# A change to a kernel

A Trainium2 kernel in raw Bass. Each change is traced through the code before it is run; then its result is given, and at the end why.

## The inputs

From the reference program:

~~~python
kernel_name = 'mk_conv_preact_d2_conv_nchw192_10dd82'
~~~

The reference program's inputs, by name, type and shape:

~~~text
x: float32 [4, 192, 64, 64]
L0_conv_gn_gamma: float32 [192]
L0_conv_gn_beta: float32 [192]
L0_conv_in_proj_w: float32 [768, 192]
L0_conv_conv1d_w: float32 [384, 4]
L0_conv_conv1d_b: float32 [384]
L0_conv_x_proj_w: float32 [44, 384]
L0_conv_dt_proj_w: float32 [384, 12]
L0_conv_dt_proj_b: float32 [384]
L0_conv_A_log: float32 [384, 16]
L0_conv_Dskip: float32 [384]
L0_conv_le_w: float32 [384, 1, 3, 3]
L0_conv_out_proj_w: float32 [192, 384]
L0_conv_proj_out_w: float32 [192, 192]
L1_conv_w_qkv: float32 [576, 192]
L1_conv_b_qkv: float32 [576]
L1_conv_w_dw: float32 [576, 1, 3, 3]
L1_conv_b_dw: float32 [576]
L1_conv_w_proj: float32 [192, 192]
L1_conv_b_proj: float32 [192]
L1_conv_temperature: float32 [4, 1, 1]
~~~

## The kernel

This version passes the check below. Parts that the changes do not touch are left out, as marked.

~~~python
from contextlib import ExitStack
import concourse.bass as bass
import numpy as np
from concourse import mybir
F32 = mybir.dt.float32
F16 = mybir.dt.float16
ALU = mybir.AluOpType
ACT = mybir.ActivationFunctionType
ds = bass.ds
C = 192
H = W = 64
L = H * W
CB = 96
NCB = C // CB
DIN = 2 * C
DB = DIN // 128
NST = 16
DTR = 12
GROUP = C // 32
HEADS = 4
HD = C // HEADS
BANK = 512
NCH = L // BANK
ROWS = BANK // W
TC = 1024
NTC = L // TC
# ... lines 27 to 29 left out
VROW = 64
# ... lines 31 to 33 left out
        self.sem, self.n = sem, 0
    def on(self, ins, by=1):
# ... lines 36 to 42 left out
class Phase:
    def __init__(self, nc, name):
        self.nc, self.name, self.ctx, self.sems = nc, f"{name}{nc.next_id()}", ExitStack(), []
    def __enter__(self):
        self.ctx.__enter__()
        return self
    def __exit__(self, *e):
        if e[0] is None:
            end_phase(self.nc, self.sems)
        return self.ctx.__exit__(*e)
    def sb(self, name, shape, dt=F32):
        return self.ctx.enter_context(self.nc.sbuf_tensor(f"{self.name}_{name}", shape, dt))
    def ps(self, name, shape):
        return self.ctx.enter_context(self.nc.psum_tensor(f"{self.name}_ps_{name}", shape, F32))
    def sem(self, name):
        s = self.ctx.enter_context(self.nc.semaphore(f"{self.name}_{name}"))
        self.sems.append(s)
        return s
# ... lines 61 to 87 left out
            def _(sp):
                for dst, src in loads:
                    sp.dma_start(dst, src).then_inc(loaded, 16)
            @block.tensor
            def _(pe):
                pe.wait_ge(loaded, 16 * len(loads))
                for m in range(DB):
                    for k in range(NCB):
                        mm = pe.matmul(comb_ps[:, m, 0:C], op_w[:, k, m * 128:(m + 1) * 128], po_w[:, k, :],
                                       start=(k == 0), stop=(k == NCB - 1))
                mm.then_inc(combined, 1)
            @block.scalar
            def _(act):
                act.wait_ge(loaded, 16 * len(loads))
                act.activation(keep["a"][:, :, :], keep["a"][:, :, :], ACT.Exp).then_inc(a_exp, 1)
            @block.vector
            def _(dve):
                dve.wait_ge(loaded, 16 * len(loads))
                dve.tensor_scalar(keep["le"][:, :, 4:5], keep["le"][:, :, 4:5], 1.0, None, ALU.add)
                dve.tensor_scalar(keep["temp"][:, 0, :], temp[:, :], 1.0 / QSCALE ** 2, None, ALU.mult)
                dve.tensor_scalar(tabs[:, :], temp[:, :], -1.0, None, ALU.mult).then_inc(tmp, 1)
                dve.wait_ge(tmp, 1)
                dve.tensor_tensor(tabs[:, :], tabs[:, :], temp[:, :], ALU.max).then_inc(tmp, 1)
                dve.wait_ge(tmp, 2)
                dve.tensor_scalar(tabs[:, :], tabs[:, :], -1.0, SHIFT_FREE, ALU.mult, ALU.add).then_inc(tmp, 1)
                dve.wait_ge(tmp, 3)
                dve.tensor_scalar(keep["temp"][:, 1, :], tabs[:, :], 0.0, None, ALU.min)
                dve.wait_ge(a_exp, 1)
                dve.tensor_scalar(keep["a"][:, :, :], keep["a"][:, :, :], -1.0, None, ALU.mult)
                dve.wait_ge(combined, 1)
                dve.tensor_copy(keep["w_out"][:, :, :], comb_ps[:, :, 0:C])
# ... lines 119 to 128 left out
        self.keep, self.x, self.ps, self.whole = keep, x, ps, whole
# ... lines 130 to 136 left out
        self.scale = ph.sb("gn_scale", [CB, NCB])
# ... lines 138 to 210 left out
def layer0_project(nc, io, keep, dram, b):
    with Phase(nc, "l0pre") as ph:
# ... lines 213 to 218 left out
        ps = ph.ps("ps", [128, 8, BANK])
# ... lines 220 to 238 left out
        with nc.Block() as block:
            @block.sync
            def _(sp):
                load_image(sp, x, io["x"][ds(b, 1)].rearrange("a (k p) l -> p (a k) l", p=CB), gn.x_in)
                sp.dma_start(w_in[:, :, :], io["in_proj_t"]).then_inc(w_in_in, 16)
                for m in range(DB):
                    sp.wait_ge(u_ready, m + 1)
                    sp.dma_start(dram["u"][m], u_c[:, m, :]).then_inc(u_stored, 16)
                sp.wait_ge(dbl_ready, NCH)
                sp.dma_start(dram["bc"], dbl[DTR:, :]).then_inc(bc_stored, 16)
                for q in range(NQ):
                    m, c = divmod(q, NTC)
                    sp.wait_ge(delta_ready, q + 1)
                    sp.dma_start(dram["delta"][m][:, c * TC:(c + 1) * TC], views[q % NSETS][2]
                                 ).then_inc(delta_stored[q % NSETS], 16)
                sp.wait_ge(u_stored, 16 * DB)
                sp.wait_ge(bc_stored, 16)
                sp.wait_ge(z_stored[0], 32)
                sp.wait_ge(z_stored[1], 16)
                for s in delta_stored:
                    sp.wait_ge(s, 16 * NQ // NSETS)
            @block.tensor
            def _(pe):
# ... lines 262 to 264 left out
                def project(t):
# ... lines 266 to 270 left out
                    for k in range(NCB):
                        mm = pe.matmul(ps[:, t % 4, :], w_in[:, k, m * 128:(m + 1) * 128],
# ... lines 273 to 277 left out
                for c in range(NCH):
                    if c >= 4:
                        pe.wait_ge(dbl_ready, c - 3)
                    for k in range(DB):
                        mm = pe.matmul(ps[0:DTR + 2 * NST, 4 + c % 4, :], keep["x_proj"][:, k, :],
# ... lines 283 to 285 left out
                for q in range(NQ):
# ... lines 287 to 289 left out
                    for c in range(2):
                        col = chunk * TC + c * BANK
                        mm = pe.matmul(ps[:, 4 + 2 * (q % 2) + c, :], keep["dt_proj"][:, m, :],
# ... lines 293 to 297 left out
            def _(act):
                gn.scalar(act)
                def unload_u(m):
# ... lines 301 to 304 left out
                    for c in range(NCH):
                        t = m * NCH + c
                        act.wait_ge(tile_done, t + 1)
                        src = ps[:, t % 4, :].rearrange("p (r two w) -> p r two w", two=2, w=W)
                        dst = u_raw[:, m % 2, 3 + c * BANK:3 + (c + 1) * BANK].rearrange(
                            "p (r two w) -> p r two w", two=2, w=W)
                        act.activation(dst[:, :, 0, :], src[:, :, 0, :], ACT.Copy)
                        act.activation(dst[:, :, 1, :], src[:, :, 1, ::-1], ACT.Copy).then_inc(tile_read, 1)
# ... lines 313 to 315 left out
                def silu_z(t):
# ... lines 317 to 320 left out
                    act.activation(z_s[:, m % 2, c * BANK:(c + 1) * BANK], ps[:, t % 4, :], ACT.Silu).then_inc(tile_read, 1)
                    if c == NCH - 1:
                        act.wait_ge(tile_read, t + 1)
                        act.dma_start(dram["z"][m], z_s[:, m % 2, :]).then_inc(z_stored[m % 2], 16)
# ... lines 325 to 332 left out
                def softplus_front(q):
# ... lines 334 to 344 left out
                    act.activation(buf[0], buf[0], ACT.Exp, scale=-1.0).then_inc(e_ready, 1)
# ... lines 346 to 358 left out
            def _(dve):
                dve.memset(u_raw[:, :, 0:3], 0.0).then_inc(pads, 1)
                gn.vector(dve)
                for k in range(NCB):
                    dve.tensor_scalar(x[:, k, :], x[:, k, :], gn.scale[:, k:k + 1], gn.shift[:, k:k + 1],
                                      ALU.mult, ALU.add).then_inc(x_norm, 1)
                tap = Count(tap_done)
                for m in range(DB):
                    for half in range(2):
                        lo = half * L // 2
                        dst = u_c[:, m, lo:lo + L // 2]
                        dve.wait_ge(tile_read, NCH * m + NCH // 2 * (half + 1))
                        for k in range(4):
                            src = u_raw[:, m % 2, lo + k:lo + k + L // 2]
                            w = conv_w[:, k, m:m + 1]
                            if k == 0:
                                ins = dve.tensor_scalar(dst, src, w, None, ALU.mult)
                            else:
                                ins = dve.scalar_tensor_tensor(dst, src, w, dst, ALU.mult, ALU.add)
                            if k < 3:
                                dve.wait_ge(tap_done, tap.on(ins))
                        ins.then_inc(conv, 1)
                for c in range(NCH):
                    dve.wait_ge(xp_done, c + 1)
                    dve.tensor_copy(dbl[:, c * BANK:(c + 1) * BANK], ps[0:DTR + 2 * NST, 4 + c % 4, :]).then_inc(dbl_ready, 1)
                def add_one(q):
                    buf = views[q % NSETS]
                    dve.wait_ge(e_ready, q + 1)
                    dve.tensor_scalar(buf[1], buf[0], 1.0, None, ALU.add).then_inc(w_ready, 1)
                def correct(q):
                    buf = views[q % NSETS]
                    dve.wait_ge(w_ready, q + 1)
                    dve.scalar_tensor_tensor(buf[0], buf[1], -1.0, buf[0], ALU.add, ALU.subtract).then_inc(half_ready, 1)
# ... lines 392 to 394 left out
                def finish(q):
# ... lines 396 to 398 left out
                    dve.tensor_tensor(buf[2], buf[2], buf[3], ALU.add).then_inc(delta_ready, 1)
# ... lines 400 to 406 left out
class Attention:
    def __init__(self, ph, keep, dram, b, units, s_bufs, o_bufs):
        self.keep, self.units, self.steps = keep, units, len(units) * KT
# ... lines 410 to 432 left out
    def unit(self, i):
        h, chunk = self.units[i]
        return slice(h * HD, (h + 1) * HD), chunk * TC, self.order.index(h) % self.kv_bufs, i % self.q_bufs
# ... lines 436 to 439 left out
    def load(self, sp, i):
        rows, col, kv, qb = self.unit(i)
        sem = self.loaded[i % 2]
        if i >= 2:
            sp.wait_ge(self.pv_done, KT * (i - 1))
        for half in range(2):
            dst = slice(half * HD, (half + 1) * HD)
            if self.new_head(i):
                sp.dma_start(self.k[dst, kv, :], self.dk[half, rows, :]).then_inc(sem, 16)
            for part in range(2):
                sp.dma_start(self.q[dst, qb, part, :], self.dq[part, rows, ds(col, TC)]).then_inc(sem, 16)
        if self.new_head(i):
            sp.dma_start(self.v[:, kv, :, 0:HD], self.dv[self.units[i][0]]).then_inc(sem, 16)
    def store(self, sp, i):
        rows, col, _, _ = self.unit(i)
        h, buf = self.units[i][0], i % self.o_bufs
        sp.wait_ge(self.o_ready, i + 1)
        for half in range(2):
            sp.dma_start(self.do[rows, ds(col + half * BANK, BANK)],
                         self.o[half * VROW:half * VROW + HD, buf, :]).then_inc(self.stored[buf], 16)
            sp.dma_start(self.dden[h:h + 1, ds(col + half * BANK, BANK)],
# ... lines 461 to 468 left out
    def scores(self, pe, g):
        i, t = divmod(g, KT)
        _, _, kv, qb = self.unit(i)
# ... lines 472 to 475 left out
        for half in range(2):
            cols = slice(half * BANK, (half + 1) * BANK)
            for part in range(2):
                mm = pe.matmul(self.s_ps[:, g % self.s_bufs, cols], self.k[:, kv, t * 128:(t + 1) * 128],
                               self.q[:, qb, part, cols], start=(part == 0), stop=(part == 1))
        mm.then_inc(self.s_ready, 1)
    def weigh(self, pe, g):
        i, t = divmod(g, KT)
# ... lines 484 to 489 left out
        for half in range(2):
            mm = pe.matmul(self.o_ps[half * VROW:(half + 1) * VROW, i % self.o_bufs, :], self.v[:, kv, t, :],
                           self.p[:, g % 3, half * BANK:(half + 1) * BANK], start=(t == 0), stop=(t == KT - 1))
        mm.then_inc(self.pv_done, 1)
    def tensor(self, pe, g):
        self.scores(pe, g)
        if g >= 2:
            self.weigh(pe, g - 2)
        if g == self.steps - 1:
            self.weigh(pe, g - 1)
            self.weigh(pe, g)
    def scalar(self, act, g):
        h = self.units[g // KT][0]
        act.wait_ge(self.s_ready, g + 1)
        if g >= 3:
            act.wait_ge(self.pv_done, g - 2)
        act.activation(self.p[:, g % 3, :], self.s_ps[:, g % self.s_bufs, :], ACT.Exp,
                       bias=self.keep["temp"][:, 1, h:h + 1], scale=self.keep["temp"][:, 0, h:h + 1]
                       ).then_inc(self.p_ready, 1)
    def finished(self, g):
        if g == self.steps - 1:
            return g // KT
        return g // KT - 1 if g % KT == 1 and g > KT else None
    def wait_sums(self, eng, i):
        eng.wait_ge(self.pv_done, KT * (i + 1))
        if i >= self.o_bufs:
            eng.wait_ge(self.stored[i % self.o_bufs], 64 * (i // self.o_bufs))
    def sums(self, i):
        return self.o[:, i % self.o_bufs, :], self.o_ps[0:VROW + HD + 1, i % self.o_bufs, :]
    def read_by_vector(self, dve, i):
        self.wait_sums(dve, i)
        dve.tensor_copy(*self.sums(i)).then_inc(self.o_ready, 1)
# ... lines 522 to 527 stand in the diff
        att = Attention(ph, keep, dram, b, units, *((2, 1) if scan else (3, 2)))
        NS = NST * DB
        ALL = NS * NTC
        PIECES = TC // BANK
        NG, NU = att.steps, len(units)
        chunk_in = [[ph.sem(f"chunk_in{i}_{m}") for m in range(DB)] for i in range(2)]
        y_stored = [ph.sem(f"y_stored{i}") for i in range(2)]
        BCS = 3
        bc_in = [ph.sem(f"bc_in{i}") for i in range(BCS)]
        du_done, y_init, da_ready = ph.sem("du_done"), ph.sem("y_init"), ph.sem("da_ready")
        dbu_ready, h_ready, hc_ready = ph.sem("dbu_ready"), ph.sem("h_ready"), ph.sem("hc_ready")
        y_done, carried, cleared = ph.sem("y_done"), ph.sem("carried"), ph.sem("cleared")
        if scan:
            delta = ph.sb("delta", [128, 2, DB, TC])
            du = ph.sb("du", [128, 2, DB, TC])
            y = ph.sb("y", [128, 2, DB, TC])
            bc = ph.sb("bc", [128, BCS, 2, TC])
            da = ph.sb("da", [128, 3, TC])
            hc = ph.sb("hc", [128, 3, TC])
            h = ph.ps("h", [128, 3, BANK])
            carry = ph.sb("carry", [128, NS])
        swap_at = [min(NST * NTC * (2 * i + 1) // (2 * NU) + BCS, NST * NTC - 1) for i in range(NU)]
        def split(s):
            j, r = divmod(s, NS)
            return j, r // DB, r % DB, s // DB
        def place(q):
            s, i = divmod(q, PIECES)
            return s, slice(i * BANK, (i + 1) * BANK)
        def token(name, j):
            return dram[name].rearrange("m p l -> p m l")[:, :, j * TC:(j + 1) * TC]
        def load_chunk(sp, j, m):
            if j >= 2:
                sp.wait_ge(h_ready, (j - 1) * NS * PIECES)
            sp.dma_start(delta[:, j % 2, m, :], token("delta", j)[:, m, :]).then_inc(chunk_in[j % 2][m], 16)
            sp.dma_start(du[:, j % 2, m, :], token("u", j)[:, m, :]).then_inc(chunk_in[j % 2][m], 16)
        def load_bc(sp, a):
            if a >= BCS:
                sp.wait_ge(hc_ready, (a - BCS + 1) * DB * PIECES)
            j, n = divmod(a, NST)
            for i in range(2):
                src = dram["bc"][i * NST + n:i * NST + n + 1, j * TC:(j + 1) * TC]
                sp.dma_start(bc[:, a % BCS, i, :], src.partition_broadcast(128).rearrange("p a l -> p (a l)")
                             ).then_inc(bc_in[a % BCS], 16)
        def store_y(sp, j):
            for m in range(DB):
                sp.wait_ge(y_done, (NS * (j + 1) - DB + m + 1) * PIECES)
                sp.dma_start(token("y", j)[:, m, :], y[:, j % 2, m, :]).then_inc(y_stored[j % 2], 16)
        with nc.Block(no_gpsimd_drain=True) as block:
            @block.sync
            def _(sp):
# ... lines 578 to 582 left out
                if scan:
                    load_chunk(sp, 0, 0)
                    load_bc(sp, 0)
                    for m in range(1, DB):
                        load_chunk(sp, 0, m)
                    for a in range(1, NST * NTC):
                        load_bc(sp, a)
                        if a in swap_at:
                            swap_units(swap_at.index(a))
                        if a % NST == 4 and a // NST + 1 < NTC:
                            for m in range(DB):
                                load_chunk(sp, a // NST + 1, m)
                        if a % NST == 2 and a >= NST:
                            store_y(sp, a // NST - 1)
                    store_y(sp, NTC - 1)
# ... lines 598 to 602 left out
                if scan:
                    for i in range(2):
                        sp.wait_ge(y_stored[i], 16 * DB * len(range(i, NTC, 2)))
                att.end(sp)
            @block.tensor
            def _(pe):
                for g in range(NG):
                    att.tensor(pe, g)
            @block.scalar
            def _(act):
                def decay(s):
                    j, n, m, _ = split(s)
                    if n == 0:
                        act.wait_ge(chunk_in[j % 2][m], 32 * (j // 2 + 1))
                    if s >= 3:
                        act.wait_ge(h_ready, (s - 2) * PIECES)
                    act.activation(da[:, s % 3, :], delta[:, j % 2, m, :], ACT.Exp,
                                   scale=keep["a"][:, m, n:n + 1]).then_inc(da_ready, 1)
                ahead = min(3, ALL) if NU else ALL
                for i in range(min(2, NU)):
                    att.load(act, i)
                if scan:
                    for s in range(ahead):
                        decay(s)
                for g in range(NG):
                    if scan:
                        for s in share(g, NG, ALL - ahead):
                            decay(s + ahead)
                    att.scalar(act, g)
                    if scan and att.finished(g) is not None:
                        att.read_by_scalar(act, att.finished(g))
            @block.gpsimd
            def _(pool):
                att.ones_beside_v(pool)
                if not scan:
                    return
                for q in range(ALL * PIECES):
                    s, cols = place(q)
                    j, n, m, _ = split(s)
                    pool.wait_ge(hc_ready, q + 1)
                    if n == 0:
                        pool.wait_ge(y_init, DB * j + m + 1)
                    else:
                        pool.wait_ge(y_done, q + 1 - DB * PIECES)
                    pool.tensor_tensor(y[:, j % 2, m, cols], y[:, j % 2, m, cols], hc[:, s % 3, cols],
                                       ALU.add).then_inc(y_done, 1)
            @block.vector
            def _(dve):
# ... lines 651 to 654 left out
                def start_block(j, m):
                    i = DB * j + m
                    dve.wait_ge(chunk_in[j % 2][m], 32 * (j // 2 + 1))
                    if j >= 2:
                        dve.wait_ge(y_stored[j % 2], 16 * DB * (j // 2))
                    dve.tensor_scalar(y[:, j % 2, m, :], du[:, j % 2, m, :], keep["inner"][:, 2, m:m + 1], None,
                                      ALU.mult).then_inc(y_init, 1)
                    dve.wait_ge(y_init, i + 1)
                    dve.tensor_tensor(du[:, j % 2, m, :], delta[:, j % 2, m, :], du[:, j % 2, m, :],
                                      ALU.mult).then_inc(du_done, 1)
                    dve.wait_ge(du_done, i + 1)
                def inflow(q):
                    s, cols = place(q)
                    j, n, m, a = split(s)
                    if cols.start == 0:
                        if n == 0:
                            start_block(j, m)
                        dve.wait_ge(bc_in[a % BCS], 32 * (a // BCS + 1))
                    if q >= 3:
                        dve.wait_ge(hc_ready, q - 2)
                        dve.wait_ge(carried, q - 2)
                    dve.tensor_tensor(h[:, q % 3, :], du[:, j % 2, m, cols], bc[:, a % BCS, 0, cols],
                                      ALU.mult).then_inc(dbu_ready, 1)
                def recur(q):
                    s, cols = place(q)
                    col = s % NS
                    dve.wait_ge(da_ready, s + 1)
                    dve.wait_ge(dbu_ready, q + 1)
                    if cols.start > 0:
                        dve.wait_ge(carried, q)
                    elif s >= NS:
                        dve.wait_ge(carried, q - NS * PIECES + PIECES)
                    dve.tensor_tensor_scan(h[:, q % 3, :], da[:, s % 3, cols], h[:, q % 3, :], carry[:, col:col + 1],
                                           ALU.mult, ALU.add).then_inc(h_ready, 1)
                def keep_last(q):
                    col = place(q)[0] % NS
                    dve.wait_ge(h_ready, q + 1)
                    dve.tensor_copy(carry[:, col:col + 1], h[:, q % 3, BANK - 1:BANK]).then_inc(carried, 1)
                def outflow(q):
                    s, cols = place(q)
                    a = split(s)[3]
                    dve.wait_ge(h_ready, q + 1)
                    if s >= 3:
                        dve.wait_ge(y_done, q + 1 - 3 * PIECES)
                    dve.tensor_tensor(hc[:, s % 3, cols], h[:, q % 3, :], bc[:, a % BCS, 1, cols],
                                      ALU.mult).then_inc(hc_ready, 1)
                dve.memset(carry[:, :], 0.0).then_inc(cleared, 1)
# ... lines 702 to 711 left out
def layer0_finish(nc, io, keep, dram, x, b, units):
    with Phase(nc, "l0post") as ph:
# ... lines 714 to 717 left out
        ps = ph.ps("ps", [128, 3, BANK])
# ... lines 719 to 723 left out
        QROWS = TC // W
        PER = TC // BANK
        NT = NTC * NCB * PER
        def place(t):
            quarter, rest = divmod(t, NCB * PER)
            mo, c = divmod(rest, PER)
            col = quarter * TC + c * BANK
            return quarter, mo, slice(col, col + BANK), slice(c * BANK, (c + 1) * BANK)
        with nc.Block(no_gpsimd_drain=True) as block:
            @block.sync
            def _(sp):
                for m in range(DB):
                    for half in range(2):
# ... lines 737 to 739 left out
                        sp.dma_start(y_in[:, cols], dram["y"][m][:, cols]).then_inc(yz_in[half], 16)
# ... lines 741 to 747 left out
                dst = dram["x1"][ds(b, 1)].rearrange("a k p l -> p (a k) l")
# ... lines 749 to 755 left out
            def _(pool):
                for m in range(DB):
                    pool.memset(pad[:, m, 0::PADW - 1, :], 0.0)
                    pool.memset(pad[:, m, 1:H + 1, 0::PADW - 1], 0.0).then_inc(border, 1)
                att.ones_beside_v(pool)
            @block.tensor
            def _(pe):
                for g in range(att.steps):
                    att.tensor(pe, g)
                for t in range(NT):
                    quarter, mo, _, cols = place(t)
                    pe.wait_ge(conv, max(DB * (quarter + 1), 2 * DB - 1))
                    if t >= 3:
                        pe.wait_ge(x1_ready, t - 2)
                    for k in range(DB):
                        mm = pe.matmul(ps[0:CB, t % 3, :], keep["w_out"][:, k, mo * CB:(mo + 1) * CB],
                                       acc[:, quarter % 2, k, cols], start=(k == 0), stop=(k == DB - 1))
                    mm.then_inc(tile_done, 1)
            @block.scalar
            def _(act):
                for g in range(att.steps):
                    att.scalar(act, g)
                    if (i := att.finished(g)) is not None:
                        att.read_by_scalar(act, i)
            @block.vector
            def _(dve):
                taps = Count(tap)
                def gate(m, half):
                    rows = slice(half * H // 4, (half + 1) * H // 4)
                    inner = pad[:, m, 1:H + 1, 1:W + 1].rearrange("p (r two) w -> p r two w", two=2)[:, rows]
# ... lines 786 to 790 left out
                def convolve(quarter, m):
# ... lines 792 to 795 left out
                    dst = acc[:, quarter % 2, m, :].rearrange("p (r w) -> p r w", w=W)
                    for k in range(9):
                        r = quarter * QROWS + k // 3
                        src = pad[:, m, r:r + QROWS, k % 3:k % 3 + W]
                        w = keep["le"][:, m, k:k + 1]
                        if k == 0:
                            ins = dve.tensor_scalar(dst, src, w, None, ALU.mult)
                        else:
                            ins = dve.scalar_tensor_tensor(dst, src, w, dst, ALU.mult, ALU.add)
# ... lines 805 to 823 left out
def layer1_project(nc, io, keep, dram, x, b, units):
    with Phase(nc, "l1pre") as ph:
# ... lines 826 to 839 left out
        ps = ph.ps("ps", [128, 2, BANK])
# ... lines 841 to 873 left out
        with nc.Block(no_gpsimd_drain=True) as block:
# ... lines 875 to 896 left out
            def _(pool):
                for i in range(2):
                    pool.memset(pad[:, i, 0::PADW - 1, :], 0.0)
                    pool.memset(pad[:, i, 1:H + 1, 0::PADW - 1], 0.0).then_inc(border, 1)
                att.ones_beside_v(pool)
            @block.tensor
            def _(pe):
                def project(j, steps):
# ... lines 905 to 907 left out
                    for c in range(NCH):
# ... lines 909 to 911 left out
                        for k in range(NCB):
                            mm = pe.matmul(ps[0:CB, t % 2, :], w_qkv[:, k, j * CB:(j + 1) * CB],
# ... lines 914 to 917 left out
                def lengths(j):
# ... lines 919 to 921 left out
                    for c in range(NTC):
                        pe.wait_ge(sq_ready, j * NTC + c + 1)
                        for i in range(TC // 128):
                            mm = pe.matmul(out[:, :, c * TC // 128 + i], sq[:, c % 2, i * 128:(i + 1) * 128],
# ... lines 926 to 932 left out
                def turn_v(j):
                    for g in range(KT // 4):
# ... lines 935 to 940 left out
                        for i in range(4):
                            col = (4 * g + i) * 128
                            mm = pe.transpose(ps[:, t % 2, i * CB:(i + 1) * CB], qkv[:, j % 2, col:col + 128],
# ... lines 944 to 960 left out
            def _(act):
# ... lines 962 to 981 left out
                def lengths(j):
                    act.wait_ge(conv, j + 1)
                    for c in range(NTC):
# ... lines 985 to 987 left out
                        act.activation(sq[:, c % 2, :], qkv[:, j % 2, c * TC:(c + 1) * TC], ACT.Square).then_inc(sq_ready, 1)
                    act.wait_ge(ss_done, NTC * (j + 1))
# ... lines 990 to 992 left out
                def unload_inverse(j):
# ... lines 994 to 996 left out
                    act.activation(inv_t[:, :], ss_ps[0:2 * KT, 128:256], ACT.Copy).then_inc(inv_t_ready, 1)
# ... lines 998 to 1009 left out
                for j in range(2):
                    if j == 1:
                        act.wait_ge(vt_stored, 16)
                    for g in range(KT // 4):
                        t = NQKV + j * (KT // 4) + g
                        act.wait_ge(tile_done, t + 1)
                        act.activation(vt[:, :, 4 * g:4 * g + 4, :],
                                       ps[:, t % 2, 0:4 * CB].rearrange("p (i h c) -> p h i c", i=4, h=2),
                                       ACT.Copy).then_inc(tile_read, 1)
                    act.wait_ge(tile_read, NQKV + NCH * (j + 1))
                    dst = dram["v"][ds(b, 1)].rearrange("a h p t c -> p (a h) (t c)")
# ... lines 1021 to 1025 left out
            def _(dve):
                gn.vector(dve)
                for k in range(NCB):
                    dve.tensor_scalar(x[:, k, :], x[:, k, :], gn.scale[:, k:k + 1], gn.shift[:, k:k + 1],
                                      ALU.mult, ALU.add).then_inc(x_norm, 1)
                taps = Count(tap)
                def convolve(j):
                    halves = 2 if j in (0, NB - 1) else 1
                    for half in range(halves):
# ... lines 1035 to 1037 left out
                        dst = qkv[:, j % 2, r0 * W:(r0 + n) * W].rearrange("p (r w) -> p r w", w=W)
                        for k in range(9):
                            src = pad[:, j % 2, r0 + k // 3:r0 + k // 3 + n, k % 3:k % 3 + W]
                            w = keep["dw"][:, k, j:j + 1]
                            if k == 0:
                                ins = dve.tensor_scalar(dst, src, w, b_dw[:, j:j + 1], ALU.mult, ALU.add)
                            else:
                                ins = dve.scalar_tensor_tensor(dst, src, w, dst, ALU.mult, ALU.add)
                            if k < 8:
                                dve.wait_ge(tap, taps.on(ins))
                            if k == 3 and 1 <= j <= NQK:
                                invert(j - 1)
                        if half < halves - 1:
                            ins.then_inc(conv_half, 1)
                    ins.then_inc(conv, 1)
                def invert(j):
                    dve.wait_ge(root, j + 1)
                    dve.tensor_scalar(length[:, :], length[:, :], 1e-12, 1.0 / QSCALE, ALU.max, ALU.mult).then_inc(clipped, 1)
                    dve.wait_ge(clipped, j + 1)
                    dve.reciprocal(inv[:, :], length[:, :]).then_inc(inv_ready, 1)
                def normalize(j):
                    dve.wait_ge(inv_b_in, 32 * (j + 1))
                    for i in range(2):
                        cols = slice(i * HALF, (i + 1) * HALF)
                        dve.tensor_tensor(qkv[:, j % 2, cols], qkv[:, j % 2, cols], inv_b[:, cols], ALU.mult).then_inc(unit, 1)
# ... lines 1063 to 1078 left out
def layer1_finish(nc, io, keep, dram, b):
    with Phase(nc, "l1post") as ph:
# ... lines 1081 to 1084 left out
        ps = ph.ps("ps", [128, 8, BANK])
        den_in, den_inv, inv_stored = ph.sem("den_in"), ph.sem("den_inv"), ph.sem("inv_stored")
        o_in = [ph.sem(f"o_in{i}") for i in range(NTC)]
        r_in = [ph.sem(f"r_in{i}") for i in range(NTC)]
        scaled, tile_done, ready, stored = ph.sem("scaled"), ph.sem("tile_done"), ph.sem("ready"), ph.sem("stored")
        b_proj = keep["chan"][:, 2, :]
        PER = TC // BANK
        NT = NTC * NCB * PER
        def place(t):
            chunk, rest = divmod(t, NCB * PER)
            mo, c = divmod(rest, PER)
            return mo, slice(chunk * TC + c * BANK, chunk * TC + (c + 1) * BANK)
        with nc.Block(no_gpsimd_drain=True) as block:
            @block.sync
            def _(sp):
                d = dram["den"][ds(b, 1)].rearrange("a h (t l) -> (a h t) l", l=128)
                sp.dma_start(den[:, :], d).then_inc(den_in, 16)
                for i in range(NTC):
                    cols = slice(i * TC, (i + 1) * TC)
                    sp.dma_start(o[:, :, cols], dram["o"][ds(b, 1)].rearrange("a (k p) l -> p (a k) l", p=CB)[:, :, cols]
                                 ).then_inc(o_in[i], 16)
                    sp.dma_start(x[:, :, cols], dram["x1"][ds(b, 1)].rearrange("a k p l -> p (a k) l")[:, :, cols]
                                 ).then_inc(o_in[i], 16)
                dst = io["out"][ds(b, 1)].rearrange("a (k p) l -> p (a k) l", p=CB)
                for i in range(NTC):
                    cols = slice(i * TC, (i + 1) * TC)
                    sp.wait_ge(ready, NCB * PER * (i + 1))
                    sp.dma_start(dst[:, :, cols], x[:, :, cols]).then_inc(stored, 16)
                sp.wait_ge(stored, 16 * NTC)
            @block.scalar
            def _(act):
                act.wait_ge(den_inv, 1)
                act.dma_start(dram["rden"].rearrange("h (t l) -> (h t) l", l=128), den[:, :]).then_inc(inv_stored, 16)
                act.wait_ge(inv_stored, 16)
                for i in range(NTC):
                    cols = slice(i * TC, (i + 1) * TC)
                    for h in range(HEADS):
                        k, half = divmod(h, 2)
                        src = dram["rden"][h:h + 1, cols].partition_broadcast(HD).rearrange("p a l -> p (a l)")
                        act.dma_start(r[half * HD:(half + 1) * HD, k, cols], src).then_inc(r_in[i], 16)
            @block.tensor
            def _(pe):
                for t in range(NT):
                    mo, cols = place(t)
                    pe.wait_ge(scaled, t // (NCB * PER) + 1)
                    if t >= 8:
                        pe.wait_ge(ready, t - 7)
                    for k in range(NCB):
                        mm = pe.matmul(ps[0:CB, t % 8, :], keep["w_proj"][:, k, mo * CB:(mo + 1) * CB],
                                       o[:, k, cols], start=(k == 0), stop=(k == NCB - 1))
                    mm.then_inc(tile_done, 1)
            @block.vector
            def _(dve):
                dve.wait_ge(den_in, 16)
                dve.reciprocal(den[:, :], den[:, :]).then_inc(den_inv, 1)
                def scale(i):
                    cols = slice(i * TC, (i + 1) * TC)
                    dve.wait_ge(o_in[i], 32)
                    dve.wait_ge(r_in[i], 16 * HEADS)
                    dve.tensor_tensor(o[:, :, cols], o[:, :, cols], r[:, :, cols], ALU.mult).then_inc(scaled, 1)
                scale(0)
                for i in range(NTC):
                    if i + 1 < NTC:
                        scale(i + 1)
                    for t in range(NCB * PER * i, NCB * PER * (i + 1)):
                        mo, cols = place(t)
                        dve.wait_ge(tile_done, t + 1)
                        dve.scalar_tensor_tensor(x[:, mo, cols], ps[0:CB, t % 8, :], b_proj[:, mo:mo + 1], x[:, mo, cols],
                                                 ALU.add, ALU.add).then_inc(ready, 1)
def build(nc, io):
    batches = io["x"].shape[0]
    scratch = {
        "u": ([DB, 128, L], F32), "z": ([DB, 128, L], F32), "delta": ([DB, 128, L], F32), "y": ([DB, 128, L], F32),
        "bc": ([2 * NST, L], F32), "inv": ([8, L], F32), "rden": ([HEADS, L], F32),
        "x1": ([batches, NCB, CB, L], F32), "q": ([batches, 2, C, L], F16), "k": ([batches, 2, C, L], F16),
        "v": ([batches, HEADS, 128, KT, HD], F32), "o": ([batches, C, L], F32), "den": ([batches, HEADS, L], F32),
    }
    dram = {k: nc.dram_tensor(f"scratch_{k}", shape, dt, kind="Internal").ap() for k, (shape, dt) in scratch.items()}
    kept = {
        "ident": [128, 128], "group_mean": [CB, CB], "all_mean": [CB, CB], "head_sum": [CB, 2],
        "x_proj": [128, DB, DTR + 2 * NST], "dt_proj": [DTR, DB, 128], "w_proj": [CB, NCB, C],
        "chan": [CB, 3, NCB], "inner": [128, 7, DB], "le": [128, DB, 9], "a": [128, DB, NST],
        "dw": [CB, 11, 6], "w_out": [128, DB, C], "temp": [128, 2, HEADS],
    }
    with ExitStack() as ctx:
        keep = {k: ctx.enter_context(nc.sbuf_tensor(f"keep_{k}", shape, F32)) for k, shape in kept.items()}
        setup(nc, io, keep)
        heads, last = range(HEADS), HEADS - 1
        beside_finish = [(last, 0)]
        beside_project = [(last, i) for i in range(1, NTC)]
        def between(b, units0, units1):
            with nc.sbuf_tensor(f"x_between{nc.next_id()}", [CB, NCB, L], F32) as x:
# ... lines 1177 to 1183 stand in the diff
                layer0_project(nc, io, keep, dram, b)
                scan_and_attend(nc, keep, dram, b - 1, True, heads[:last])
                between(b, beside_finish, beside_project)
                layer1_finish(nc, io, keep, dram, b - 1)
        scan_and_attend(nc, keep, dram, batches - 1, False, heads)
        layer1_finish(nc, io, keep, dram, batches - 1)
def lay_out(inputs):
    a = {k.split("_conv_")[-1] if "_conv_" in k else k: np.asarray(v) for k, v in inputs.items()}
    w_dw = a["w_dw"].reshape(3 * C, 9)
    rows = lambda v, p: v.reshape(-1, p).T
    eye = np.eye(128, dtype=np.float32)
    group = np.kron(np.eye(CB // GROUP, dtype=np.float32), np.full((GROUP, GROUP), 1.0 / GROUP, np.float32))
    heads = np.kron(np.eye(2, dtype=np.float32), np.ones((HD, 1), np.float32))
    blocks = lambda w, p: w.reshape(-1, p, w.shape[1]).transpose(1, 0, 2)
    inner = np.stack([rows(a["conv1d_b"], 128), rows(a["dt_proj_b"], 128), rows(a["Dskip"], 128)]
                     + [rows(a["conv1d_w"][:, k], 128) for k in range(4)], axis=1)
    dw = np.stack([rows(w_dw[:, k], CB) for k in range(9)] + [rows(a["b_qkv"], CB), rows(a["b_dw"], CB)], axis=1)
    return {
        "x": a["x"].reshape(-1, C, L),
        "ident": eye,
        "group_mean": group,
        "all_mean": np.full((CB, CB), 1.0 / C, np.float32),
        "head_sum": heads,
        "in_proj_t": blocks(a["in_proj_w"].T, CB),
        "x_proj_t": blocks(a["x_proj_w"].T, 128),
        "dt_proj_t": a["dt_proj_w"].T.reshape(DTR, DB, 128),
        "out_proj": blocks(a["out_proj_w"], CB),
        "proj_out_t": blocks(a["proj_out_w"].T, CB),
# ... lines 1212 to 1214 left out
        "inner": inner,
# ... lines 1216 to 1220 left out
def kernel(**inputs):
# ... lines 1222 to 1225 left out
    for name, a in lay_out(inputs).items():
        a = np.ascontiguousarray(a)
        arrays[f"in_{name}"] = a
        io[name] = nc.dram_tensor(f"in_{name}", a.shape, mybir.dt.from_np(a.dtype), kind="ExternalInput").ap()
    batches = io["x"].shape[0]
    io["out"] = nc.dram_tensor("out", (batches, C, L), F32, kind="ExternalOutput").ap()
# ... lines 1232 to 1234 left out
~~~

## The check

Each version is built for the chip and then run in the instruction-level simulator with its race detector on. The run must end, and the outputs must be finite and agree with the reference within bounds. A version can fail by a data race, a semaphore race, a deadlock, NaN or inf, wrong values, a read of memory that it has not written, or a refusal by the build. The simulator fills memory that was never written with NaN and refuses most reads of bytes that still belong to an earlier tile.

## Change 1, to the kernel above

~~~diff
--- before.py
+++ after.py
@@ -522,6 +522,154 @@
     def read_by_scalar(self, act, i):
         self.wait_sums(act, i)
         act.activation(*self.sums(i), ACT.Copy).then_inc(self.o_ready, 1)
+def scan_alone(nc, keep, dram):
+    with Phase(nc, "scan") as ph:
+        NS = NST * DB
+        ALL = NS * NTC
+        R = 3
+        delta = ph.sb("delta", [128, 2, DB, TC])
+        u = ph.sb("u", [128, 2, DB, TC])
+        du = ph.sb("du", [128, 2, DB, TC])
+        y = ph.sb("y", [128, DB, TC])
+        bc = ph.sb("bc", [128, R, 2, TC])
+        da = ph.sb("da", [128, R, TC])
+        dbu = ph.sb("dbu", [128, R, TC])
+        h = ph.sb("h", [128, R, TC])
+        hc = ph.sb("hc", [128, R, TC])
+        carry = ph.sb("carry", [128, NS])
+        skip = ph.sb("skip", [128, DB, 128])
+        YS = 4
+        sums = ph.ps("y", [128, YS, TC])
+        chunk_in = [[ph.sem(f"chunk_in{i}_{m}") for m in range(DB)] for i in range(2)]
+        bc_in = [ph.sem(f"bc_in{i}") for i in range(R)]
+        y_stored = [ph.sem(f"y_stored{m}") for m in range(DB)]
+        prepared, du_ready, da_ready = ph.sem("prepared"), ph.sem("du_ready"), ph.sem("da_ready")
+        dbu_ready, h_ready, hc_ready = ph.sem("dbu_ready"), ph.sem("h_ready"), ph.sem("hc_ready")
+        summed, y_ready, carried = ph.sem("summed"), ph.sem("y_ready"), ph.sem("carried")
+        def split(s):
+            j, r = divmod(s, NS)
+            return j, r // DB, r % DB, s // DB
+        def load_chunk(sp, j, m):
+            if j >= 2:
+                sp.wait_ge(summed, (j - 1) * NS)
+            for dst, name in ((delta, "delta"), (u, "u")):
+                sp.dma_start(dst[:, j % 2, m, :], dram[name][m, :, j * TC:(j + 1) * TC]).then_inc(chunk_in[j % 2][m], 16)
+        def load_bc(sp, a):
+            if a >= R:
+                sp.wait_ge(hc_ready, (a - R + 1) * DB)
+            j, n = divmod(a, NST)
+            for i in range(2):
+                src = dram["bc"][i * NST + n:i * NST + n + 1, j * TC:(j + 1) * TC]
+                sp.dma_start(bc[:, a % R, i, :], src.partition_broadcast(128).rearrange("p a l -> p (a l)")
+                             ).then_inc(bc_in[a % R], 16)
+        def store_y(sp, i):
+            j, m = divmod(i, DB)
+            sp.wait_ge(y_ready, i + 1)
+            sp.dma_start(dram["y"][m, :, j * TC:(j + 1) * TC], y[:, m, :]).then_inc(y_stored[m], 16)
+        with nc.Block(no_gpsimd_drain=True) as block:
+            @block.sync
+            def _(sp):
+                load_chunk(sp, 0, 0)
+                load_bc(sp, 0)
+                for m in range(1, DB):
+                    load_chunk(sp, 0, m)
+                for a in range(1, NST * NTC):
+                    load_bc(sp, a)
+                    j, n = divmod(a, NST)
+                    if n == R + 1 and j >= 1:
+                        for m in range(DB):
+                            store_y(sp, (j - 1) * DB + m)
+                    if n == R + 2 and j + 1 < NTC:
+                        for m in range(DB):
+                            load_chunk(sp, j + 1, m)
+                for m in range(DB):
+                    store_y(sp, (NTC - 1) * DB + m)
+                for m in range(DB):
+                    sp.wait_ge(y_stored[m], 16 * NTC)
+            @block.tensor
+            def _(pe):
+                pe.wait_ge(prepared, 1)
+                for s in range(ALL):
+                    j, n, m, _ = split(s)
+                    i = j * DB + m
+                    if n == 0:
+                        pe.wait_ge(chunk_in[j % 2][m], 32 * (j // 2 + 1))
+                        if i >= YS:
+                            pe.wait_ge(y_ready, i - YS + 1)
+                        for c in range(0, TC, BANK):
+                            pe.matmul(sums[:, i % YS, c:c + BANK], skip[:, m, :], u[:, j % 2, m, c:c + BANK],
+                                      start=True, stop=False)
+                    pe.wait_ge(hc_ready, s + 1)
+                    for c in range(0, TC, BANK):
+                        mm = pe.matmul(sums[:, i % YS, c:c + BANK], keep["ident"][:, :], hc[:, s % R, c:c + BANK],
+                                       start=False, stop=(n == NST - 1))
+                    mm.then_inc(summed, 1)
+            @block.scalar
+            def _(act):
+                def decay(s):
+                    j, n, m, _ = split(s)
+                    if n == 0:
+                        act.wait_ge(chunk_in[j % 2][m], 32 * (j // 2 + 1))
+                    act.activation(da[:, s % R, :], delta[:, j % 2, m, :], ACT.Exp,
+                                   scale=keep["a"][:, m, n:n + 1]).then_inc(da_ready, 1)
+                for s in range(R):
+                    decay(s)
+                act.wait_ge(prepared, 1)
+                for s in range(ALL):
+                    j, n, m, _ = split(s)
+                    col, i = s % NS, j * DB + m
+                    act.wait_ge(h_ready, s + 1)
+                    act.activation(carry[:, col:col + 1], h[:, s % R, TC - 1:TC], ACT.Copy).then_inc(carried, 1)
+                    if s + R < ALL:
+                        decay(s + R)
+                    if n == NST - 1:
+                        act.wait_ge(summed, s + 1)
+                        if j >= 1:
+                            act.wait_ge(y_stored[m], 16 * j)
+                        act.activation(y[:, m, :], sums[:, i % YS, :], ACT.Copy).then_inc(y_ready, 1)
+            @block.vector
+            def _(dve):
+                def inflow(s):
+                    j, n, m, a = split(s)
+                    if n == 0:
+                        i = DB * j + m
+                        dve.wait_ge(chunk_in[j % 2][m], 32 * (j // 2 + 1))
+                        if j >= 2:
+                            dve.wait_ge(dbu_ready, (j - 1) * NS)
+                        dve.tensor_tensor(du[:, j % 2, m, :], delta[:, j % 2, m, :], u[:, j % 2, m, :],
+                                          ALU.mult).then_inc(du_ready, 1)
+                        dve.wait_ge(du_ready, i + 1)
+                    dve.wait_ge(bc_in[a % R], 32 * (a // R + 1))
+                    if s >= R:
+                        dve.wait_ge(h_ready, s - R + 1)
+                    dve.tensor_tensor(dbu[:, s % R, :], du[:, j % 2, m, :], bc[:, a % R, 0, :], ALU.mult).then_inc(dbu_ready, 1)
+                def recur(s):
+                    col = s % NS
+                    dve.wait_ge(da_ready, s + 1)
+                    dve.wait_ge(dbu_ready, s + 1)
+                    if s >= R:
+                        dve.wait_ge(hc_ready, s - R + 1)
+                        dve.wait_ge(carried, s - R + 1)
+                    dve.tensor_tensor_scan(h[:, s % R, :], da[:, s % R, :], dbu[:, s % R, :], carry[:, col:col + 1],
+                                           ALU.mult, ALU.add).then_inc(h_ready, 1)
+                def outflow(s):
+                    a = split(s)[3]
+                    dve.wait_ge(h_ready, s + 1)
+                    if s >= R:
+                        dve.wait_ge(summed, s - R + 1)
+                    dve.tensor_tensor(hc[:, s % R, :], h[:, s % R, :], bc[:, a % R, 1, :], ALU.mult).then_inc(hc_ready, 1)
+                dve.memset(carry[:, :], 0.0)
+                for m in range(DB):
+                    ins = dve.tensor_scalar(skip[:, m, :], keep["ident"][:, :], keep["inner"][:, 2, m:m + 1], None, ALU.mult)
+                ins.then_inc(prepared, 1)
+                dve.wait_ge(prepared, 1)
+                for s in range(-1, ALL + 1):
+                    if s + 1 < ALL:
+                        inflow(s + 1)
+                    if 0 <= s < ALL:
+                        recur(s)
+                    if s >= 1:
+                        outflow(s - 1)
 def scan_and_attend(nc, keep, dram, b, scan, heads):
     with Phase(nc, "mix") as ph:
         units = [(h, j) for h in heads for j in range(NTC)]
@@ -1177,7 +1325,7 @@
                 layer0_finish(nc, io, keep, dram, x, b, units0)
                 layer1_project(nc, io, keep, dram, x, b, units1)
         layer0_project(nc, io, keep, dram, 0)
-        scan_and_attend(nc, keep, dram, 0, True, [])
+        scan_alone(nc, keep, dram)
         between(0, [], [])
         if batches > 1:
             with nc.Fori(1, batches) as b:
~~~

### Trace

1. The diff, in order.
 - Hunk 1 adds `scan_alone`. Its SBUF buffers are delta, u, du, y, bc, da, dbu, h, hc, carry and skip. It adds PSUM `sums` and 21 semaphores.
 - SP loads chunks and bc rows and stores y.
 - PE sums skip·u and every hc in PSUM.
 - ACT makes da, copies carry and unloads y.
 - DVE does inflow, recur and outflow.
 - Hunk 2 replaces `scan_and_attend(nc, keep, dram, 0, True, [])` with `scan_alone(nc, keep, dram)`.

2. Sizes. DB = 3, NTC = 4, NS = 48, ALL = 192, R = 3.
 - delta, u, du and bc take 24576 bytes each, 98304 in all. y, da, dbu, h and hc take 12288 each, 61440 in all. carry takes 192 and skip 1536, giving 161472 bytes.
 - The `kept` tensors come to about 7.9 KB, so the total is near 169 KB against roughly 208 KiB usable.
 - `sums` is 4 × 1024 × 4 = 16384 bytes, exactly eight banks. Setup's PSUM belongs to a helper that has ended, and `kept` is SBUF only. Space holds.

3. Chunk loads. Does chunk 2 overwrite data still in use?
 - `sp.wait_ge(summed, (j - 1) * NS)` gives 48 for chunk 2 and 96 for chunk 3.
 - summed = 48 needs hc_ready = 48, hence h_ready = 48, da_ready = 48 and every du of chunk 0. PE's own reads of u precede its summed matmuls, and the Trainium skill's TensorE page says matmuls complete in program order.
 - All readers of slot 0 are finished. Every wait for 32 on `chunk_in[0][m]` has also passed before a later increment can arrive; each wait takes both DMAs' full 32, then 64.

4. bc ring. `load_bc(a)` for a = 3 waits hc_ready ≥ 3, the three outflows of a = 0. For a = 63 it waits 61·3 = 183, the last outflow of a = 60.
 - Inflow waits 32·(a//3+1): 32 for a = 0, 64 for a = 3, 704 for a = 63.
 - Outflow has no bc wait of its own, but inflow of the same s took it earlier on the same queue. The ring is ordered both ways.

5. da and decay. ACT fills 0, 1 and 2, then writes `decay(s + R)` only after `h_ready >= s + 1`. Slot s%3 was read by recur(s), now complete. recur(s) waits da_ready s+1; the last is 192, and `s + R < ALL` stops at exactly 192 decays.

6. DVE order. The loop runs inflow(s+1), recur(s), outflow(s-1).
 - inflow(3) waits h_ready 1, so recur(0) has read dbu slot 0.
 - recur(3) waits hc_ready 1 and carried 1, so both readers of h slot 0 are done. outflow(0) ran at iteration 1.
 - outflow(3) waits summed 1, so PE has read hc slot 0.
 - For du at j = 2, dbu_ready ≥ 48 covers all chunk 0 inflows, and `du_ready >= i + 1` covers the read after write. recur waits dbu_ready s+1 and outflow waits h_ready s+1, so same-engine dependencies carry waits.
 - At the tail, s = 192 issues only outflow(191).

7. carry. Who supplies it for s < 48? `dve.memset(carry[:, :], 0.0)` has no increment, but the last skip multiply increments prepared and both DVE and ACT wait for it.
 - Does that cover the memset? The Trainium skill describes VectorE's queue as strict FIFO, with one intervening op already removing the measured stale read. Three multiplies and a completion wait stand between, which closes the first use.
 - For s = 48, column 0 was written by ACT at s = 0; recur(48) waits carried ≥ 46. ACT overwrites column s%48 only after h_ready s+1, when that scan has read its initial value.

8. PSUM sums. Group i = 3j+m uses slot i%4, two whole banks.
 - At n = 0 each bank gets one `start=True` matmul with skip as weights; later ident matmuls use `start=False`. Does an interleaved group clear another's bits? Three groups are open in different slots, and the clear covers only the bank written.
 - i = 4 (s = 49) reuses slot 0 after y_ready ≥ 1; i = 11 waits y_ready ≥ 8. ACT unloads i only after summed s+1 at n = 15, so both its banks are complete. PE then works in other banks. No bank collision is left.
 - Each matmul writes 512 fp32 columns from SBUF operands. skip is diagonal, so its transpose gives D·u, matching the old y initial value; ident adds each hc. `ident` and `inner` loads fall in left-out lines, but both names are in `kept` and produced at those shapes by `lay_out`.

9. y output. ACT writes `y[:, m, :]` for j ≥ 1 after y_stored[m] ≥ 16j, and the store waits y_ready i+1. y_ready rises in order of i. SP ends on 64 per m, so all DRAM writes land before the block closes, ahead of the reader in `layer0_finish`.

10. Is there a cycle?
 - SP at a = 16j+4 has already issued that bc row, then waits y_ready up to 3j. That needs summed 48j and the preceding stores, all earlier work.
 - At a = 16j+5 it waits summed 48j for chunk j+1. bc rows through that a are issued, so DVE can proceed past 48j.
 - ACT at s = 48j+45 runs decay(48j+48), needing chunk j+1, before unloading group 3j. PE does not need that unload until s = 48j+49. For j = 0, chunk 1 is loaded at a = 5 with no summed wait.
 - DVE's outflow(48j+52) waits summed 48j+50, which needs y_ready 3j+1, supplied by ACT at s = 48j+45. Nothing there waits on later DVE work. The chain always points backwards.

11. Legality and hunk 2. The scan takes SBUF tensors and an SBUF pointer, all starting at partition 0, with op pair mult, add as before. ACT reading 1024 PSUM columns spans two banks; the Trainium skill says one instruction may read several banks. Pool receives no work. The removed call had an empty head list, so it computed only y.

12. Weighing. The riskiest new access is PE reopening a sums slot beside ACT's unloading. `pe.wait_ge(y_ready, i - YS + 1)` closes it, with `act.wait_ge(summed, s + 1)` on the other side. Carry moving to ACT is next, and the carried and h_ready waits close it. No fault was found; the forecast is that this version passes.

Verdict before the run: it passes the check (chance of passing: 92 in 100).

### Result

The version passed the check.

## Why change 1 passed

A near version deadlocked:

~~~text
DeadlockException: Deadlock detected!
simulate(): machine quiescent with 52 timeline(s) still parked — deadlock:
  core 0 I-1025: parked on SemWait { wait: SyncWait { sync_type: semaphore, id: 156, ant_name: Some("scan954_hc_ready"), wait_mode: sem_ge_imm, wait_value: Some(51), wait_reg: None }, receive_overhead_ns: 0 }
  core 0 I-1377: parked on SemWait { wait: SyncWait { sync_type: semaphore, id: 156, ant_name: Some("scan954_hc_ready"), wait_mode: sem_ge_imm, wait_value: Some(51), wait_reg: None }, receive_overhead_ns: 29 }
[cut]
~~~

From that version to this one:

~~~diff
--- before.py
+++ after.py
@@ -531,5 +531,5 @@
         u = ph.sb("u", [128, 2, DB, TC])
         du = ph.sb("du", [128, 2, DB, TC])
-        y = ph.sb("y", [128, 2, TC])
+        y = ph.sb("y", [128, DB, TC])
         bc = ph.sb("bc", [128, R, 2, TC])
         da = ph.sb("da", [128, R, TC])
@@ -543,5 +543,5 @@
         chunk_in = [[ph.sem(f"chunk_in{i}_{m}") for m in range(DB)] for i in range(2)]
         bc_in = [ph.sem(f"bc_in{i}") for i in range(R)]
-        y_stored = [ph.sem(f"y_stored{i}") for i in range(2)]
+        y_stored = [ph.sem(f"y_stored{m}") for m in range(DB)]
         prepared, du_ready, da_ready = ph.sem("prepared"), ph.sem("du_ready"), ph.sem("da_ready")
         dbu_ready, h_ready, hc_ready = ph.sem("dbu_ready"), ph.sem("h_ready"), ph.sem("hc_ready")
@@ -566,5 +566,5 @@
             j, m = divmod(i, DB)
             sp.wait_ge(y_ready, i + 1)
-            sp.dma_start(dram["y"][m, :, j * TC:(j + 1) * TC], y[:, i % 2, :]).then_inc(y_stored[i % 2], 16)
+            sp.dma_start(dram["y"][m, :, j * TC:(j + 1) * TC], y[:, m, :]).then_inc(y_stored[m], 16)
         with nc.Block(no_gpsimd_drain=True) as block:
             @block.sync
@@ -585,6 +585,6 @@
                 for m in range(DB):
                     store_y(sp, (NTC - 1) * DB + m)
-                for i in range(2):
-                    sp.wait_ge(y_stored[i], 16 * len(range(i, NTC * DB, 2)))
+                for m in range(DB):
+                    sp.wait_ge(y_stored[m], 16 * NTC)
             @block.tensor
             def _(pe):
@@ -625,7 +625,7 @@
                     if n == NST - 1:
                         act.wait_ge(summed, s + 1)
-                        if i >= 2:
-                            act.wait_ge(y_stored[i % 2], 16 * (i // 2))
-                        act.activation(y[:, i % 2, :], sums[:, i % YS, :], ACT.Copy).then_inc(y_ready, 1)
+                        if j >= 1:
+                            act.wait_ge(y_stored[m], 16 * j)
+                        act.activation(y[:, m, :], sums[:, i % YS, :], ACT.Copy).then_inc(y_ready, 1)
             @block.vector
             def _(dve):
~~~

The place most easily broken is ACT's wait for a free y buffer, because SP issues stores late. SP reaches the stores of j = 0 only at a = 20, after `load_bc` waits of 51 (a = 19) and 54 (a = 20) on hc_ready.

In the near version y had two slots, so at s = 47 (i = 2) ACT waited for `y_stored[0]` ≥ 16, the store of i = 0. It had issued decays only through s = 50. In the iteration at s = 51, DVE's `recur(51)` needs da_ready 52 and stands before `outflow(50)`, so hc_ready stops at 50. SP at `load_bc(19)` needs 51. PE at s = 50 also needs 51. The two printed waits on 51 are likely these; the message names no engine.

In this version `y[:, m, :]` has a slot per m and `if j >= 1` drops the wait for j = 0. ACT passes s = 47. Its first such wait is at s = 93 for `y_stored[0]` ≥ 16. SP's store at a = 20 needs hc_ready 54 and y_ready 1, both reachable earlier. At j = 3, s = 189 needs 48, whose last store is issued after a = 52 (hc_ready 150). The deciding rule comes from the code: each queue blocks in order at its waits.

The trace in hindsight. The forecast was right. Step 10 decided it, by checking that SP, ACT, PE and DVE wait only on earlier work. Step 10 touched one edge only in passing, in the words "and the preceding stores", and did not count it: ACT's `y_stored` wait against SP's late store, the very edge that closed the cycle in the near version. Step 9 quotes that wait, but only for write order. Recounted, the edge points backwards here: s = 93 waits on a store that needs hc_ready 54. Step 12 ranked the sums slot and carry above it. Step 8 relied on left-out loads for `ident` and `inner`, and said so; the pass settles that doubt in the simulator. The memset order of step 7 is not run on a chip.

To carry over. When an engine reuses an output buffer after a store that another queue issues late, compute the count that queue must reach before the store and check that the waiting engine has already issued enough work for it. Test buffer depth for progress, not only for overwrite order.
